# A change to a kernel

A Trainium2 kernel in raw Bass. Each change is traced through the code before it is run; then its result is given, and at the end why.

## The inputs

From the reference program:

~~~python
kernel_name = 'mk_perceiver_d1_seqx_r4_670a15'
~~~

The reference program's inputs, by name, type and shape:

~~~text
x: float32 [4, 256, 256]
ctx_1024: float32 [4, 4096, 256]
L0_xattn_w1_w: float32 [256, 256]
L0_xattn_w1_b: float32 [256]
L0_xattn_w2_w: float32 [256, 512]
L0_xattn_w2_b: float32 [256]
L0_attn_q_w: float32 [256, 256]
L0_attn_q_b: float32 [256]
L0_attn_k_w: float32 [256, 256]
L0_attn_k_b: float32 [256]
L0_attn_v_w: float32 [256, 256]
L0_attn_v_b: float32 [256]
L0_attn_o_w: float32 [256, 256]
L0_attn_o_b: float32 [256]
L0_ffn_gate_w: float32 [8, 256]
L0_ffn_wg: float32 [8, 1024, 256]
L0_ffn_wu: float32 [8, 1024, 256]
L0_ffn_wd: float32 [8, 256, 1024]
~~~

## The kernel

This version passes the check below. Parts that the changes do not touch are left out, as marked.

~~~python
import concourse.bass as bass
from concourse import mybir
from contextlib import ExitStack
F32 = mybir.dt.float32
F32R = mybir.dt.float32r
I32 = mybir.dt.int32
ALU = mybir.AluOpType
ACT = mybir.ActivationFunctionType
X_AXIS = mybir.AxisListType.X
P = 128
BATCH, NTOK, D = 4, 256, 256
KEYS = 4096
TOK = BATCH * NTOK
TILES = TOK // P
TPB = NTOK // P
DUOS = TILES // 2
DC = D // P
KT = KEYS // P
BANK = 512
TPG = BANK // P
CHUNKS = KEYS // BANK
PIECES = KEYS // BANK
PAIR = 2
PAIRS = KT // PAIR
HEADS, DH, WIN = 16, 16, 64
HPC = P // DH
SEEN = [P, P + WIN]
KEY0 = [0, P - WIN]
UNITS = [(t, hc) for t in range(2) for hc in range(DC)]
GROUPS = [HPC * (t + 1) // 4 for t, _ in UNITS]
GROUP0 = [sum(GROUPS[:u]) for u in range(len(UNITS))]
E, INNER, TOPK = 8, 1024, 2
IC = INNER // P
# ... lines 34 to 36 left out
SLOT_TILES = (TOK * TOPK + E * (P - 1)) // P
SLOTS = SLOT_TILES * P
ROW = D + 2
# ... lines 40 to 50 left out
def perceiver(nc, x, ctx, w1_w, w1_b, w2_w, w2_b, q_w, q_b, k_w, k_b, v_w, v_b, o_w, o_b,
              gate_w, wg, wu, wd, out):
    stack = ExitStack()
    with stack:
        def sb(name, cols, dt=F32):
            return stack.enter_context(nc.sbuf_tensor(name, [P, cols], dt))
        def sem(name):
            return stack.enter_context(nc.semaphore(name))
        wt_dram = nc.dram_tensor("turned_weights", [E, P, NMAT * MAT], F32).ap()
        xg_dram = nc.dram_tensor("rows_by_expert", [SLOTS, ROW], F32).ap()
# ... lines 61 to 75 left out
        xn_f, xnT_f, w1T_f, w1_nat, w2_nat, q_nat, k_nat, v_nat, o_nat = cut(
            region_s, [TILES * D, DC * TOK, DC * D, DC * D, DC * 2 * D, DC * D, DC * D, DC * D, DC * D])
        xn = xn_f.rearrange("p (t d) -> p t d", t=TILES)
        xnT = xnT_f.rearrange("p (c n) -> p c n", c=DC)
        w1T = w1T_f.rearrange("p (c n) -> p c n", c=DC)
        qT_f, kT_f, v_f, x2nT_f, sl0, sl1, sl2, sl3 = cut(region_a, [DC * TOK] * 4 + [HPC * P] * 2 + [HPC * NTOK] * 2)
        qT, kT, x2nT = [r.rearrange("p (c n) -> p c n", c=DC) for r in (qT_f, kT_f, x2nT_f)]
# ... lines 83 to 94 left out
        rows = [r.rearrange("p (t d) -> p t d", t=TILES) for r in (rows0, rows1)]
# ... lines 96 to 104 left out
        bfT_t = sb("bfT", DC * TOK)
        bfT = bfT_t[:, :].rearrange("p (c n) -> p c n", c=DC)
# ... lines 107 to 117 left out
        qwT = sb("qwT", DC * D)[:, :].rearrange("p (c n) -> p c n", c=DC)
        kwT = sb("kwT", DC * D)[:, :].rearrange("p (c n) -> p c n", c=DC)
        vwT = sb("vwT", DC * D)[:, :].rearrange("p (c n) -> p c n", c=DC)
        owT = sb("owT", DC * D)[:, :].rearrange("p (c n) -> p c n", c=DC)
        gwT = sb("gwT", DC * E)[:, :].rearrange("p (c e) -> p c e", c=DC)
        ident = sb("ident", P)
        no_row = sb("no_row", ROW)
# ... lines 125 to 130 left out
        qbc = sb("qb_cols", DC)
        kbc = sb("kb_cols", DC)
# ... lines 133 to 150 left out
        above_f, ties_f, cmp23_f = cut(region_w[:, 4 * MAT - 2048:4 * MAT], [TILES * E * E] * 2 + [SLOT_TILES * (E - 1)])
# ... lines 152 to 156 left out
        nth = [sb(f"choice{n}", TILES * E)[:, :].rearrange("p (t e) -> p t e", t=TILES) for n in range(TOPK)]
# ... lines 158 to 161 left out
        picked = [sb(f"picked{n}", TILES * E)[:, :].rearrange("p (t e) -> p t e", t=TILES) for n in range(TOPK)]
        psel = [sb(f"prob{n}", TILES) for n in range(TOPK)]
# ... lines 164 to 166 left out
        slotf = [sb(f"slotf{n}", TILES) for n in range(TOPK)]
        slot = [sb(f"slot{n}", TILES, I32) for n in range(TOPK)]
        before = sb("chosen_before", TILES * E)[:, :].rearrange("p (t e) -> p t e", t=TILES)
# ... lines 170 to 174 left out
        tileno = sb("tile_numbers", SLOT_TILES)
        owner_f = sb("owner_f", SLOT_TILES)
        owner = sb("owner", SLOT_TILES, I32)
        cmp23 = cmp23_f.rearrange("p (j e) -> p j e", j=SLOT_TILES)
        psum = stack.enter_context(nc.psum_tensor("psum", [P, 8 * BANK], F32))
        bank = [psum[:, n * BANK:(n + 1) * BANK] for n in range(8)]
        consts = sem("consts")
        pool_step = sem("pool_step")
        x_loaded = [sem(f"x_loaded{s}") for s in range(DUOS)]
        w1_loaded, w2_loaded, small_loaded, biases_loaded = sem("w1_loaded"), sem("w2_loaded"), sem("small_loaded"), sem("biases_loaded")
        zero_stored = sem("zero_stored")
# ... lines 186 to 190 left out
        setup_done, setup_act, setup_dve = sem("setup_done"), sem("setup_act"), sem("setup_dve")
# ... lines 192 to 196 left out
        max_ready, exp_done = sem("max_ready"), sem("exp_done")
        probs_turned, probsT_high, probsT_ready = sem("probs_turned"), sem("probsT_high"), sem("probsT_ready")
        pv_done = sem("pv_done")
# ... lines 200 to 206 stand in the diff
        inv_ready, normed = sem("inv_ready"), sem("normed")
        local_turned, localT_ready, localpv_done = sem("local_turned"), sem("localT_ready"), sem("localpv_done")
        heads_ready = sem("heads_ready")
        p2c_done = sem("p2c_done")
        p3_done, p3_act, logits_out = sem("p3_done"), sem("p3_act"), sem("logits_out")
        lm_ready, gate_exp = sem("lm_ready"), sem("gate_exp_done")
        chosen_ready, counts_done, ranks_done = sem("chosen_ready"), sem("counts_done"), sem("ranks_done")
        sums_ready = sem("sums_ready")
        rows_ready, probs_written = sem("rows_ready"), sem("probs_written")
        slots_ready, owner_ready = sem("slots_ready"), sem("owner_ready")
        scattered = sem("scattered")
        up_loaded = [sem(f"up_loaded{n}") for n in range(2)]
        down_loaded = [sem(f"down_loaded{n}") for n in range(2)]
        xg_loaded = [sem(f"xg_loaded{n}") for n in range(2)]
        xg_turned, xgT_high, xgT_ready = sem("xg_turned"), sem("xgT_high"), sem("xgT_ready")
        high_ready, low_ready = sem("high_ready"), sem("low_ready")
# ... lines 223 to 232 left out
        small = [(w1_nat.rearrange("p (c n) -> p c n", c=DC), w1_w.rearrange("(c p) n -> p c n", p=P)),
                 (w2_nat.rearrange("p (c n) -> p c n", c=DC), w2_w.rearrange("(c p) n -> p c n", p=P)),
                 (q_nat.rearrange("p (c n) -> p c n", c=DC), q_w.rearrange("(c p) n -> p c n", p=P)),
                 (k_nat.rearrange("p (c n) -> p c n", c=DC), k_w.rearrange("(c p) n -> p c n", p=P)),
                 (v_nat.rearrange("p (c n) -> p c n", c=DC), v_w.rearrange("(c p) n -> p c n", p=P)),
                 (o_nat.rearrange("p (c n) -> p c n", c=DC), o_w.rearrange("(c p) n -> p c n", p=P))]
        biases = [(b1c[:, :], w1_b.rearrange("(c p) -> p c", p=P)),
                 (b2r[:, :], w2_b.rearrange("(a n) -> a n", a=1).broadcast_to([P, D])),
                 (vbr[:, :], v_b.rearrange("(a n) -> a n", a=1).broadcast_to([P, D])),
                 (obr[:, :], o_b.rearrange("(a n) -> a n", a=1).broadcast_to([P, D])),
# ... lines 243 to 245 left out
        biases += [(cols[:, :], b.rearrange("(c p) -> p c", p=P)) for cols, b in ((qbc, q_b), (kbc, k_b))]
# ... lines 247 to 249 left out
        def _(sp):
            for s in range(DUOS):
                sp.dma_start(xr[:, 2 * s:2 * s + 2, :], x.rearrange("b (t p) d -> p (b t) d", p=P)[:, 2 * s:2 * s + 2, :]).then_inc(x_loaded[s], 16)
            for (dst, src), loaded in zip(small, (w1_loaded, w2_loaded) + (small_loaded,) * (len(small) - 2)):
                sp.dma_start(dst, src).then_inc(loaded, 16)
            def load_ctx(b, n, quarters):
                src = ctx[bass.ds(b, 1)].rearrange("a (p t) d -> p (a t) d", p=P)
                for q in quarters:
                    t = slice(q * KT // 4, (q + 1) * KT // 4)
                    sp.dma_start(ctx_sb[n][:, t, :], src[:, t, :]).then_inc(ctx_loaded[n][q], 16)
            def load_piece(b, k):
                e = b * EPB + k // NMAT
                m = k % NMAT
                if m < 2:
                    src = (wg, wu)[m][bass.ds(e, 1)].rearrange("a (c p) n -> p (a c) n", p=P)
                    dst = w_nat[k % 2].rearrange("p (c n) -> p c n", c=IC)
                else:
                    src = wd[bass.ds(e, 1)].rearrange("a (c p) n -> p (a c) n", p=P)
                    dst = w_nat[k % 2].rearrange("p (c n) -> p c n", c=DC)
                sp.dma_start(dst, src).then_inc(w_loaded[k % 2], 16)
            def store_piece(b, k):
                e = b * EPB + k // NMAT
                m = k % NMAT
                if k == WAITING:
                    sp.wait_ge(waiting_out, b * MATGROUPS + MATGROUPS)
                else:
                    sp.wait_ge(w_out, b * GPB_ACT + (k + 1 - (k > WAITING)) * MATGROUPS + FIRST)
                sp.dma_start(wt_dram[bass.ds(e, 1), :, m * MAT:(m + 1) * MAT].rearrange("a p n -> p (a n)"),
# ... lines 278 to 281 left out
            def two_batches(i, more):
                for n in range(2):
                    b = i * 2 + n
                    for k in range(PPB):
# ... lines 286 to 290 left out
                        if k < 4 and (n == 0 or more):
                            if k == 0:
                                sp.wait_ge(pv_done, b * PAIRS + FIRST)
                            load_ctx(b + 1, 1 - n, [k])
            with sp.Fori(0, BATCH // 2 - 1) as i:
                two_batches(i, True)
            two_batches(BATCH // 2 - 1, False)
            sp.wait_ge(owner_ready, 1)
            for n in range(2):
                sp.wait_ge(w_stored[n], 16 * E * NMAT // 2 + FIRST)
            def expert_rows(j):
                e = sp.value_load(owner[0:1, bass.ds(j, 1)], min_val=0, max_val=E - 1)
                return wt_dram[bass.ds(e, 1), :, :].rearrange("a p n -> p (a n)")
            def load_rows(j, n, waits):
                if waits:
                    sp.wait_ge(xgT_ready, j - 1)
                sp.dma_start(xg[n], xg_dram[bass.ds(j * P, P), :]).then_inc(xg_loaded[n], 16)
            def load_up(j, n, waits):
                rows = expert_rows(j)
                if waits:
                    sp.wait_ge(low_ready, (j - 1) * 4)
                sp.dma_start(w_up[n], rows[:, 0:2 * MAT]).then_inc(up_loaded[n], 16)
            def load_down(j, n, waits):
                rows = expert_rows(j)
                if waits:
                    sp.wait_ge(y_done, j - 1)
# ... lines 317 to 326 stand in the diff
            load_rows(3, 1, True)
            load_up(3, 1, True)
            load_down(2, 0, True)
            with sp.Fori(4, SLOT_TILES - 1, 2) as j2:
                load_rows(j2, 0, True)
                load_up(j2, 0, True)
                load_down(j2 - 1, 1, True)
                load_rows(j2 + 1, 1, True)
                load_up(j2 + 1, 1, True)
                load_down(j2, 0, True)
            load_rows(SLOT_TILES - 1, 0, True)
            load_up(SLOT_TILES - 1, 0, True)
            load_down(SLOT_TILES - 2, 1, True)
            load_down(SLOT_TILES - 1, 0, True)
            for n in range(2):
                sp.wait_ge(y_stored[n], 16 * ((SLOT_TILES + 1 - n) // 2))
            for t in range(TILES):
                sp.dma_start(y_of[:, t].rearrange("p k d -> p (k d)"),
                             y_dram[t * P * TOPK:(t + 1) * P * TOPK, :].rearrange("(p k) d -> p (k d)", k=TOPK)).then_inc(y_loaded[t], 16)
            for t in range(TILES):
                sp.wait_ge(out_ready, t + 1)
                sp.dma_start(out.rearrange("b (t p) d -> p (b t) d", p=P)[:, t, :], x3n[:, t, :]).then_inc(out_stored, 16)
            sp.wait_ge(out_stored, 16 * TILES)
        @block.gpsimd
        def _(pool):
# ... lines 352 to 354 left out
            nc.gpsimd.iota(no_row[:, D + 1:ROW], pattern=[[0, 1]], base=RESULTS, channel_multiplier=1,
# ... lines 356 to 372 left out
            nc.gpsimd.iota(tileno[:, :], pattern=[[1, SLOT_TILES]], base=0, channel_multiplier=0,
# ... lines 374 to 381 left out
                nc.gpsimd.affine_select(out=mask[t][:, :], in_=mask[t][:, :], compare_op=ALU.is_ge, fill=MASKED, base=WIN - t * P + KEY0[t],
                                        pattern=[[1, SEEN[t]]], channel_multiplier=-1).then_inc(consts, 1)
# ... lines 384 to 392 stand in the diff
                    if n == 0:
                        pool.wait_ge(scores_done, i * (2 * TPB * CHUNKS) + FIRST)
                        for m in range(2):
                            nc.gpsimd.tensor_copy(bf_hi[:, m], bfT[:, :, bass.ds(i * (2 * NTOK) + m * NTOK, NTOK)]).then_inc(queries_high, 1)
                    for g in range(0, PAIRS, 2):
# ... lines 398 to 403 left out
                        if g == 0 or g >= 4:
                            nc.gpsimd.tensor_tensor(pool_pause[:, g:g + 1], zeros[:, 0:1], zeros[:, 0:1], ALU.add)
                        nc.gpsimd.tensor_copy(val_hi[:, g % 4], ctx_sb[n][:, g * PAIR:(g + 1) * PAIR, :]).then_inc(val_high[0], 1)
            pool.wait_ge(pv_done, BATCH * PAIRS + FIRST)
# ... lines 408 to 413 stand in the diff
            pool.wait_ge(p2_act, 4 + 2 * DC)
            def local_queries(b, u):
                t, hc = UNITS[u]
                src = qT[:, hc, bass.ds(b * NTOK + t * P, P)].rearrange("p (a n) -> p a n", a=1).broadcast_to([P, HPC, P])
                own = head_rows[:, :].rearrange("p (h a) -> p h a", a=1).broadcast_to([P, HPC, P])
                nc.gpsimd.tensor_tensor(q_own[u % 2], src, own, ALU.mult).then_inc(q_ready, 1)
            def local_norm(b, u):
                t = UNITS[u][0]
                pool.wait_ge(inv_ready, b * len(UNITS) + u + 1)
                part = local[u][:, :, KEY0[t]:KEY0[t] + SEEN[t]]
                nc.gpsimd.tensor_tensor(part, part, hinv[:, u, :].rearrange("p (h a) -> p h a", a=1).broadcast_to([P, HPC, SEEN[t]]),
# ... lines 425 to 441 left out
            for n in range(TOPK):
                nc.gpsimd.iota(rows[n][:, :, D + 1], pattern=[[P * TOPK, TILES]], base=n, channel_multiplier=TOPK,
                               allow_small_or_imprecise_dtypes=True).then_inc(rows_ready, 1)
            pool.wait_ge(rows_ready, TOPK + 2)
            pool.wait_ge(probs_written, TOPK)
            pool.wait_ge(zero_stored, 16)
            for n in range(TOPK):
                pool.wait_ge(slots_ready, n + 1)
                for t in range(TILES):
                    pool.indirect_dma_start(
                        out=xg_dram, out_offset=bass.IndirectOffsetOnAxis(ap=slot[n][:, t:t + 1], axis=0),
                        in_=rows[n][:, t, :], in_offset=None).then_inc(scattered, 16)
            def store_results(j, n, before):
                pool.wait_ge(y_ready, j + 1)
                if before is not None:
                    pool.wait_ge(y_stored[1 - n], before)
                if j is not 0:
                    pool.wait_ge(paused, j)
                nc.gpsimd.tensor_tensor(pool_pause[:, 0:1], zeros[:, 0:1], zeros[:, 0:1], ALU.add).then_inc(paused, 1)
                pool.indirect_dma_start(
                    out=y_dram, out_offset=bass.IndirectOffsetOnAxis(ap=target[n][:, :], axis=0),
                    in_=yt[n], in_offset=None).then_inc(y_stored[n], 16)
            store_results(0, 0, None)
            store_results(1, 1, 16)
            with pool.Fori(2, SLOT_TILES - 1, 2) as j2:
                for n in range(2):
                    store_results(j2 + n, n, j2 * 8 + n * 16)
            store_results(SLOT_TILES - 1, 0, SLOT_TILES // 2 * 16)
        @block.scalar
        def _(act):
            def deviation(k, s):
                two = slice(2 * s, 2 * s + 2)
                act.wait_ge(var_ready, k * DUOS + s + 1)
                nc.scalar.activation(sd[:, two], mv[:, two, 1], ACT.Sqrt, bias=eps_c[:, :]).then_inc(sd_ready, 1)
            def turned_norm(k, dst, banks, done, at, out):
                deviation(k, 0)
                for s in range(DUOS):
                    if s + 1 < DUOS:
                        deviation(k, s + 1)
                    act.wait_ge(done, at + s)
                    copy(dst[:, :, 2 * s * P:(2 * s + 2) * P], bank[banks[s]].rearrange("p (c n) -> p c n", c=DC)).then_inc(out, 1)
            def copy(dst, src):
                return nc.scalar.activation(dst, src, ACT.Copy)
            with nc.allow_non_contiguous_dma(reason="a few small columns, once"):
                for dst, src in biases:
                    act.dma_start(dst, src).then_inc(biases_loaded, 16)
            act.wait_ge(consts, N_CONST)
            nc.scalar.activation(act_pause[:, :], zeros[:, 0:1], ACT.Sqrt)
            for s, dst in enumerate((w1T, w2T[:, 0:DC, :], w2T[:, DC:2 * DC, :])):
# ... lines 491 to 507 stand in the diff
                    b = i * 2 + n
                    def expert_out(g):
# ... lines 510 to 513 left out
                        copy(w_turn[k % 2][:, (g % MATGROUPS) * BANK:(g % MATGROUPS + 1) * BANK], bank[4 + g % 2]).then_inc(w_out, 1)
                    def ctx_out(ch):
                        for c in range(DC):
# ... lines 517 to 521 left out
                            copy(ctxT_hi[:, ch % 2, c, :], bank[c]).then_inc(ctxT_high, 1)
                    def probs(k):
                        for t in range(TPB):
                            part = scores[t][:, k * (KEYS // PIECES):(k + 1) * (KEYS // PIECES)]
                            nc.scalar.activation(part, part, ACT.Exp, bias=nmax[:, t:t + 1],
                                                 accum_out=lpart[:, t, k:k + 1]).then_inc(exp_done, 1)
                    def values_high(g):
                        if g >= 4:
                            act.wait_ge(pv_done, b * PAIRS + g - 3 + FIRST)
                        copy(val_hi[:, g % 4], ctx_sb[n][:, g * PAIR:(g + 1) * PAIR, :]).then_inc(val_high[1], 1)
# ... lines 532 to 542 left out
                    for g in range(PAIRS):
                        act.wait_ge(probs_turned, b * PAIRS + g + 1 + FIRST)
                        act.wait_ge(pv_done, b * PAIRS + max(g - 1, 0) + FIRST)
                        copy(pT_hi[:, g % 2], bank[g % 2].rearrange("p (k n) -> p k n", k=PAIR)).then_inc(probsT_high, 1)
                        if g % 2 == 0 and g // 2 + 2 < PIECES:
                            probs(g // 2 + 2)
                        elif g % 2 == 1 and g + 2 < PAIRS:
                            values_high(g + 2)
# ... lines 551 to 561 stand in the diff
                act.wait_ge(bias_ready, b * len(UNITS) + u + 1)
                for h in range(HPC):
                    part = local[u][:, h, KEY0[t]:KEY0[t] + SEEN[t]]
                    last = nc.scalar.activation(part, part, ACT.Exp, bias=hbias[:, u, h:h + 1], scale=float(DH) ** -0.5,
# ... lines 566 to 576 left out
            turned_norm(2, x3nT, range(DUOS), p3_done, 1, p3_act)
            for half in range(2):
                t = slice(half * TPG, (half + 1) * TPG)
                copy(rows[1][:, t, 0:D], x3n[:, t, :]).then_inc(rows_ready, 1)
# ... lines 581 to 583 left out
            def group_of(j, n, g):
                return w_up[n].rearrange("p (m c n) -> p m c n", m=2, c=DC)[:, g // 2, :, g % 2 * BANK:(g % 2 + 1) * BANK]
            def high(j, n, g):
                copy(w_hi[:, g % 3], group_of(j, n, g)).then_inc(high_ready, 1)
            def tile_step(j, n, first=False, last=False):
# ... lines 589 to 592 left out
                nc.scalar.activation(silu[n][:, 0:BANK], bank[0], ACT.Silu).then_inc(silu_ready, 1)
                act.wait_ge(g_done, j * 2 + 2)
                nc.scalar.activation(silu[n][:, BANK:INNER], bank[1], ACT.Silu).then_inc(silu_ready, 1)
# ... lines 596 to 602 left out
            def tile_hidT(j, n):
                for half in range(2):
                    act.wait_ge(hid_turned, j * 2 + half + 1)
                    copy(hidT[n][:, half * BANK:(half + 1) * BANK], bank[4 + half]).then_inc(hidT_ready, 1)
# ... lines 607 to 610 left out
            with act.Fori(1, SLOT_TILES - 2, 2) as j2:
                tile_step(j2, 1)
                tile_step(j2 + 1, 0)
            tile_step(SLOT_TILES - 2, 1)
            tile_step(SLOT_TILES - 1, 0, last=True)
            tile_hidT(SLOT_TILES - 1, 0)
        @block.vector
        def _(dve):
            step = [0]
            def then(ins):
                step[0] += 1
                ins.then_inc(dve_step, 1)
                dve.wait_ge(dve_step, step[0])
            def statistics(k, s):
# ... lines 625 to 627 left out
                then(last)
# ... lines 629 to 631 left out
            def normalise(k, s, dst):
                two = slice(2 * s, 2 * s + 2)
                dve.wait_ge(sd_ready, k * DUOS + s + 1)
                then(nc.vector.reciprocal(rstd[:, two], sd[:, two]))
                for t in range(2 * s, 2 * s + 2):
                    nc.vector.tensor_scalar(dst[:, t, :], xr[:, t, :], mv[:, t, 0:1], rstd[:, t:t + 1],
                                            ALU.subtract, ALU.mult).then_inc(xn_ready, 1)
            def layer_norm(k, dst, before):
                for s in range(DUOS):
                    before(s)
                    statistics(k, s)
                    if s > 0:
                        normalise(k, s - 1, dst)
# ... lines 645 to 653 stand in the diff
                                        ALU.add).then_inc(setup_dve, 1)
            step_at = step[0]
            PER = 2
            with dve.Fori(0, BATCH // 2) as i:
                for n in range(2):
# ... lines 659 to 669 left out
                    if n == 0:
                        for m in range(2):
                            dve.wait_ge(queries_high, i * 2 + m + 1)
                            nc.vector.tensor_tensor(bf_lo[:, m], bfT[:, :, bass.ds(i * (2 * NTOK) + m * NTOK, NTOK)],
                                                    bf_hi[:, m].bitcast(F32), ALU.subtract).then_inc(queries_ready, 1)
                    for ch in range(CHUNKS):
                        if ch + 1 < CHUNKS:
                            ctx_low(ch + 1)
                        for t in range(TPB):
                            dve.wait_ge(scores_done, b * (CHUNKS * TPB) + (ch * TPB + t + 1) + FIRST)
                            nc.vector.tensor_scalar(scores[t][:, ch * BANK:(ch + 1) * BANK], bank[2 + t], 1.0, LOWEST, ALU.mult, ALU.max,
# ... lines 681 to 684 left out
                    def waiting_piece(g):
# ... lines 686 to 689 left out
                        nc.vector.tensor_copy(w_turn[WAITING % 2][:, g * BANK:(g + 1) * BANK], bank[4 + at % 2]).then_inc(waiting_out, 1)
# ... lines 691 to 709 left out
                    then_b(nc.vector.tensor_reduce(lsum[:, :], lpart, axis=X_AXIS, op=ALU.add), 1)
# ... lines 711 to 716 left out
                    for t in range(TPB):
                        part = xr[:, bass.ds(b * TPB + t, 1), :].rearrange("p a d -> p (a d)")
                        last = nc.vector.scalar_tensor_tensor(out=part, in0=bank[6][:, t * D:(t + 1) * D], scalar=linv[:, t:t + 1], in1=part,
                                                              op0=ALU.mult, op1=ALU.add)
                    last.then_inc(x1_ready, 1)
            step[0] += BATCH * PER
            dve.wait_ge(x1_ready, BATCH + FIRST)
            dve.wait_ge(probs_turned, BATCH * PAIRS + FIRST)
            layer_norm(1, x2n, lambda s: None)
# ... lines 726 to 732 stand in the diff
            dve.wait_ge(p2_dve, 4)
            dve.wait_ge(zeroed, 1 + DC)
            def local_values(b):
                dve.wait_ge(localpv_done, b * len(UNITS) + FIRST)
                for t in range(TPB):
                    dst = v_own[:, t].rearrange("p c (h n) -> p (c h) n", h=HPC)[:, :, 0:DH]
                    last = nc.vector.tensor_copy(dst, v_tok[:, bass.ds(b * TPB + t, 1), :].rearrange("p a (h n) -> p (a h) n", n=DH))
                last.then_inc(v_ready, 1)
            def local_max(b, u):
# ... lines 742 to 745 left out
                for h in range(HPC):
                    at = (u * HPC * P if t == 0 else 0) + h * wide
                    last = nc.vector.tensor_tensor_reduce(
                        out=local[u][:, h, KEY0[t]:KEY0[t] + SEEN[t]], in0=psum[:, at:at + SEEN[t]], in1=mask[t][:, :],
                        scale=1.0, scalar=LOWEST, op0=ALU.add, op1=ALU.max, accum_out=hmax[:, u, h:h + 1])
# ... lines 751 to 761 left out
            def local_out(b, u):
                t, hc = UNITS[u]
                dve.wait_ge(localpv_done, b * len(UNITS) + u + 1 + FIRST)
                nc.vector.tensor_copy(headsT[:, hc, bass.ds(b * NTOK + t * P, P)], bank[6 + u % 2][:, 0:P]).then_inc(heads_ready, 1)
# ... lines 766 to 783 left out
            def output(s):
                dve.wait_ge(p2c_done, s + 1)
                part = xr[:, 2 * s:2 * s + 2, :]
                then(nc.vector.tensor_tensor(part, part, bank[s].rearrange("p (t d) -> p t d", t=2), ALU.add))
            layer_norm(2, x3n, output)
            dve.wait_ge(p3_done, 5)
            then(nc.vector.tensor_copy(lo, bank[4][:, 0:TILES * E].rearrange("p (t e) -> p t e", t=TILES)))
            def over_e(col):
                return col.rearrange("p (t a) -> p t a", a=1).broadcast_to([P, TILES, E])
            then(nc.vector.tensor_reduce(lmax[:, :], lo, axis=X_AXIS, op=ALU.max))
            nc.vector.tensor_tensor(ex, lo, over_e(lmax[:, :]), ALU.subtract).then_inc(lm_ready, 1)
            other = lo.rearrange("p t (a f) -> p t a f", a=1).broadcast_to([P, TILES, E, E])
            own = lo.rearrange("p t (e a) -> p t e a", a=1).broadcast_to([P, TILES, E, E])
            nc.vector.tensor_tensor(above, other, own, ALU.is_gt)
            then(nc.vector.tensor_tensor(ties, other, own, ALU.is_equal))
# ... lines 799 to 803 left out
            nc.vector.tensor_scalar(chosen, place, float(TOPK) - 0.5, None, ALU.is_lt).then_inc(chosen_ready, 1)
# ... lines 805 to 809 left out
            nc.vector.tensor_reduce(csum[:, :], chosen.rearrange("p t e -> p e t"), axis=X_AXIS, op=ALU.add).then_inc(sums_ready, 1)
# ... lines 811 to 820 left out
            for n in range(TOPK):
                nc.vector.tensor_tensor(rows[n][:, :, D], psel[n][:, :], ginv[:, :], ALU.mult).then_inc(probs_written, 1)
# ... lines 823 to 837 left out
            then(nc.vector.tensor_tensor(cmp23, tileno[:, :].rearrange("p (j a) -> p j a", a=1).broadcast_to([P, SLOT_TILES, E - 1]),
                                         first[:, 1:E].rearrange("p (a e) -> p a e", a=1).broadcast_to([P, SLOT_TILES, E - 1]), ALU.is_ge))
            then(nc.vector.tensor_reduce(owner_f[:, :], cmp23, axis=X_AXIS, op=ALU.add))
            nc.vector.tensor_copy(owner[:, :], owner_f[:, :]).then_inc(owner_ready, 1)
            def tile_xgT(j, n):
                dve.wait_ge(xg_turned, j + 1)
                nc.vector.tensor_copy(way[n][:, :], xg[n][:, D:ROW])
# ... lines 845 to 847 left out
            def low(n, g, count):
                dve.wait_ge(high_ready, count)
                whole = w_up[n].rearrange("p (m c n) -> p m c n", m=2, c=DC)[:, g // 2, :, g % 2 * BANK:(g % 2 + 1) * BANK]
                nc.vector.tensor_tensor(w_lo[:, g % 3], whole, w_hi[:, g % 3].bitcast(F32), ALU.subtract).then_inc(low_ready, 1)
            def tile_hid(j, n):
                for half in range(2):
                    dve.wait_ge(silu_ready, j * 2 + half + 1)
                    dve.wait_ge(u_done, j * 2 + half + 1)
                    cols = slice(half * BANK, (half + 1) * BANK)
                    last = nc.vector.tensor_tensor(hid[n][:, cols], silu[n][:, cols], bank[2 + half], ALU.mult)
# ... lines 858 to 882 left out
            with dve.Fori(3, SLOT_TILES - 2, 2) as j2:
                tile_step(j2, 1)
                tile_step(j2 + 1, 0)
            tile_step(SLOT_TILES - 2, 1)
            tile_step(SLOT_TILES - 1, 0, last=True)
            then(tile_way(SLOT_TILES - 1, 0, 16 * (SLOT_TILES // 2)))
            tile_y(SLOT_TILES - 1, 0)
            for t in range(TILES):
                dve.wait_ge(y_loaded[t], 16)
                then(nc.vector.tensor_tensor(x3n[:, t, :], y_of[:, t, 0, :], y_of[:, t, 1, :], ALU.add))
                nc.vector.tensor_tensor(x3n[:, t, :], x3n[:, t, :], xr[:, t, :], ALU.add).then_inc(out_ready, 1)
        @block.tensor
        def _(pe):
            def turn(dst, src):
                return nc.tensor.transpose(dst, src, ident[0:src.shape[0], 0:src.shape[0]])
            def turn_two(k, s, src, dst):
                pe.wait_ge(xn_ready, k * TILES + 2 * s + 2)
                for c in range(DC):
                    for t in range(2):
                        last = turn(dst[:, (c * 2 + t) * P:(c * 2 + t + 1) * P], src[:, 2 * s + t, c * P:(c + 1) * P])
                return last
            pe.wait_ge(consts, N_CONST)
            def turn_weight(nat, width, f0, s):
# ... lines 906 to 937 stand in the diff
                    def turn_ctx(ch):
                        if ch % 2 == 0:
                            pe.wait_ge(ctx_loaded[n][ch // 2], i * 16 + 16)
                        for c in range(DC):
# ... lines 942 to 945 left out
                            for k in range(TPG):
                                last = turn(bank[c][:, k * P:(k + 1) * P], ctx_sb[n][:, ch * TPG + k, c * P:(c + 1) * P])
                            last.then_inc(ctx_turned, 1)
                    def score(ch):
# ... lines 950 to 952 left out
                        for t in range(TPB):
                            pe.wait_ge(scores_out, b * (TPB * CHUNKS) + max(ch - 1, 0) * TPB + (t + 1 if ch else 0) + FIRST)
                            for c in range(DC):
                                for m, (q, k) in enumerate(((bf_lo, ctxT_hi), (bf_hi, ctxT_lo), (bf_hi, ctxT_hi))):
# ... lines 957 to 959 left out
                    def turn_expert(g):
# ... lines 961 to 967 left out
                        for q in range(TPG):
# ... lines 969 to 973 left out
                            last = turn(bank[4 + g % 2][:, q * P:(q + 1) * P], src)
# ... lines 975 to 984 left out
                    def turn_probs(g):
# ... lines 986 to 991 left out
                        for k in range(PAIR):
                            for t in range(TPB):
                                at = k * NTOK + t * P
                                last = turn(bank[g % 2][:, at:at + P], scores[t][:, (g * PAIR + k) * P:(g * PAIR + k + 1) * P])
                        last.then_inc(probs_turned, 1)
                    def weigh(g):
# ... lines 998 to 1001 left out
                        for k in range(PAIR):
                            for c in range(DC):
                                for m, (v, p) in enumerate(((val_lo, pT_hi), (val_hi, pT_lo), (val_hi, pT_hi))):
# ... lines 1005 to 1018 left out
                            last = nc.tensor.matmul(bank[6][:, t * D:(t + 1) * D], oT[:, c, t * P:(t + 1) * P], w2T[:, DC + c, :],
                                                    start=c == 0, stop=c == DC - 1)
# ... lines 1021 to 1038 stand in the diff
                for t in range(2):
# ... lines 1040 to 1046 stand in the diff
            def local_score(b, u):
                t, hc = UNITS[u]
                pe.wait_ge(q_ready, b * len(UNITS) + u + 1)
                pe.wait_ge(row_max, b * len(UNITS) + u + FIRST)
                for h in range(HPC):
                    at = u * HPC * P + h * P if t == 0 else h * NTOK
                    last = nc.tensor.matmul(psum[:, at:at + SEEN[t]], q_own[u % 2][:, h, :],
                                            kT[:, hc, bass.ds(b * NTOK + KEY0[t], SEEN[t])], start=True, stop=True)
                last.then_inc(local_done, 1)
            def local_turn(b, u, g):
# ... lines 1057 to 1059 left out
                for k in range(TPG):
                    h, kt = (g * TPG + k) // tiles, k % tiles
                    last = turn(bank[4 + at % 2][:, k * P:(k + 1) * P], local[u][:, h, kt * P:(kt + 1) * P])
                last.then_inc(local_turned, 1)
            def local_weigh(b, u):
                t, hc = UNITS[u]
# ... lines 1066 to 1069 left out
                for g in range(GROUPS[u]):
                    pe.wait_ge(localT_ready, b * sum(GROUPS) + GROUP0[u] + g + 1 + FIRST)
                    for k in range(TPG):
                        h, kt = (g * TPG + k) // tiles, k % tiles
                        last = nc.tensor.matmul(bank[6 + u % 2][:, 0:P], v_own[:, kt, hc, h * P:(h + 1) * P], pT[:, (GROUP0[u] + g) % 4, k, :],
# ... lines 1075 to 1092 left out
            for s in range(4):
                for t in range(2):
                    for c in range(DC):
                        last = nc.tensor.matmul(bank[s][:, t * D:(t + 1) * D], headsT[:, c, (2 * s + t) * P:(2 * s + t + 1) * P],
                                                owT[:, c, :], start=c == 0, stop=c == DC - 1)
# ... lines 1098 to 1105 left out
            for s in range(DUOS):
# ... lines 1107 to 1109 left out
            last = logits(DUOS - 1)
# ... lines 1111 to 1191 left out
~~~

## The check

Each version is built for the chip and then run in the instruction-level simulator with its race detector on. The run must end, and the outputs must be finite and agree with the reference within bounds. A version can fail by a data race, a semaphore race, a deadlock, NaN or inf, wrong values, a read of memory that it has not written, or a refusal by the build. The simulator fills memory that was never written with NaN and refuses most reads of bytes that still belong to an earlier tile.

## Change 1, to the kernel above

~~~diff
--- before.py
+++ after.py
@@ -200,7 +200,7 @@
         w_turned, w_out, waiting_out = sem("w_turned"), sem("w_out"), sem("waiting_out")
         oT_ready = sem("oT_ready")
         fused_done, x1_ready = sem("fused_done"), sem("x1_ready")
-        p2_done, p2_act, p2_dve = sem("p2_done"), sem("p2_act"), sem("p2_dve")
+        p2_done, proj_done, p2_act, p2_dve = sem("p2_done"), sem("proj_done"), sem("p2_act"), sem("p2_dve")
         zeroed = sem("zeroed")
         q_ready, v_ready = sem("q_ready"), sem("v_ready")
         local_done, row_max, bias_ready, local_exp = sem("local_done"), sem("row_max"), sem("bias_ready"), sem("local_exp")
@@ -317,10 +317,11 @@
                 sp.dma_start(w_down[n], rows[:, 2 * MAT:3 * MAT]).then_inc(down_loaded[n], 16)
             load_up(0, 0, False)
             load_down(0, 0, False)
+            sp.wait_ge(scattered, 16 * TOPK * TILES // 2)
+            load_up(1, 1, False)
             sp.wait_ge(scattered, 16 * TOPK * TILES)
             for n in range(2):
                 load_rows(n, n, False)
-            load_up(1, 1, False)
             load_down(1, 1, False)
             load_rows(2, 0, True)
             load_up(2, 0, True)
@@ -384,9 +385,7 @@
             nc.gpsimd.affine_select(out=head_rows[:, :], in_=head_rows[:, :], compare_op=ALU.is_ge, fill=0.0, base=DH - 1,
                                     pattern=[[DH, HPC]], channel_multiplier=-1).then_inc(consts, 1)
             pool.wait_ge(consts, N_CONST)
-            pool.dma_start(xg_dram.rearrange("(t p) d -> p t d", p=P),
-                           no_row[:, :].rearrange("p (a d) -> p a d", a=1).broadcast_to([P, SLOT_TILES, ROW])).then_inc(zero_stored, 16)
-            pool.wait_ge(setup_act, 15)
+            pool.wait_ge(setup_act, 11)
             with pool.Fori(0, BATCH // 2) as i:
                 for n in range(2):
                     b = i * 2 + n
@@ -408,6 +407,8 @@
             pool.wait_ge(w_turned, BATCH * GPB + FIRST)
             for n in range(2):
                 pool.wait_ge(w_stored[n], 16 * E * NMAT // 2 + FIRST)
+            pool.dma_start(xg_dram.rearrange("(t p) d -> p t d", p=P),
+                           no_row[:, :].rearrange("p (a d) -> p a d", a=1).broadcast_to([P, SLOT_TILES, ROW])).then_inc(zero_stored, 16)
             nc.gpsimd.memset(v_own_f, 0.0).then_inc(zeroed, 1)
             for hc in range(DC):
                 nc.gpsimd.memset(local[DC + hc][:, :, 0:KEY0[1]], 0.0).then_inc(zeroed, 1)
@@ -491,17 +492,17 @@
                 act.wait_ge(setup_done, s + 1)
                 copy(dst, bank[s].rearrange("p (c n) -> p c n", c=DC)).then_inc(setup_act, 1)
             turned_norm(0, xnT, range(3, 7), setup_done, 4, setup_act)
-            for s, dst in enumerate((qwT, kwT, vwT, owT)):
-                act.wait_ge(setup_done, 8 + s)
-                copy(dst, bank[(7 + s) % 8].rearrange("p (c n) -> p c n", c=DC)).then_inc(setup_act, 1)
             act.wait_ge(biases_loaded, 16 * len(biases))
             nc.scalar.activation(b1c[:, :], b1c[:, :], ACT.Copy, scale=float(D) ** -0.5).then_inc(b1_scaled, 1)
             act.wait_ge(b1_scaled, 1)
             for s in range(4):
-                act.wait_ge(setup_done, 12 + s)
+                act.wait_ge(setup_done, 8 + s)
                 kc, half = s // 2, s % 2
-                nc.scalar.activation(bfT[:, kc, half * BANK:(half + 1) * BANK], bank[3 + s], ACT.Identity,
+                nc.scalar.activation(bfT[:, kc, half * BANK:(half + 1) * BANK], bank[(2, 7, 0, 1)[s]], ACT.Identity,
                                      bias=b1c[:, kc:kc + 1], scale=float(D) ** -0.5).then_inc(setup_act, 1)
+            for s, dst in enumerate((qwT, kwT, vwT, owT)):
+                act.wait_ge(setup_done, 16 + s)
+                copy(dst, bank[(2, 7, 3, 4)[s]].rearrange("p (c n) -> p c n", c=DC)).then_inc(setup_act, 1)
             nc.scalar.activation(act_pause[:, :], zeros[:, 0:1], ACT.Exp)
             with act.Fori(0, BATCH // 2) as i:
                 for n in range(2):
@@ -551,11 +552,10 @@
                     for g in range(BESIDE * CHUNKS + MATGROUPS, GPB):
                         expert_out(g)
             turned_norm(1, x2nT, range(DUOS), p2_done, 1, p2_act)
-            for s in range(4, 4 + 4 * DC):
-                act.wait_ge(p2_done, s + 1)
-                dst, bias = ((qT, qbc), (kT, kbc))[(s - 4) // (2 * DC)]
-                c, half = (s - 4) // 2 % DC, s % 2
-                nc.scalar.activation(dst[:, c, half * BANK:(half + 1) * BANK], bank[s % 8], ACT.Identity,
+            for s in range(4 * DC):
+                act.wait_ge(proj_done, s + 1)
+                half, (dst, bias), c = s // (2 * DC), ((qT, qbc), (kT, kbc))[s // DC % 2], s % DC
+                nc.scalar.activation(dst[:, c, half * BANK:(half + 1) * BANK], bank[(4 + s) % 8], ACT.Identity,
                                      bias=bias[:, c:c + 1]).then_inc(p2_act, 1)
             def local_softmax(b, u):
                 t = UNITS[u][0]
@@ -645,9 +645,9 @@
                 normalise(k, DUOS - 1, dst)
             layer_norm(0, xn, lambda s: dve.wait_ge(x_loaded[s], 16))
             for s in range(4):
-                dve.wait_ge(setup_done, 16 + s)
+                dve.wait_ge(setup_done, 12 + s)
                 part = xr[:, 2 * s:2 * s + 2, :]
-                then(nc.vector.tensor_tensor(part, part, bank[(7, 2, 3, 4)[s]].rearrange("p (t d) -> p t d", t=2), ALU.add))
+                then(nc.vector.tensor_tensor(part, part, bank[3 + s].rearrange("p (t d) -> p t d", t=2), ALU.add))
                 if s == 0:
                     dve.wait_ge(biases_loaded, 16 * len(biases))
                 nc.vector.tensor_tensor(part, part, b2r[:, :].rearrange("p (a d) -> p a d", a=1).broadcast_to([P, 2, D]),
@@ -726,7 +726,7 @@
             dve.wait_ge(xn_ready, 2 * TILES)
             then(nc.vector.tensor_tensor(xr, xr, obr[:, :].rearrange("p (a d) -> p a d", a=1).broadcast_to([P, TILES, D]), ALU.add))
             for s in range(4):
-                dve.wait_ge(p2_done, 4 + 4 * DC + s + 1)
+                dve.wait_ge(proj_done, 4 * DC + s + 1)
                 nc.vector.tensor_tensor(v_tok[:, 2 * s:2 * s + 2, :], bank[(4 + 4 * DC + s) % 8].rearrange("p (t d) -> p t d", t=2),
                                         vbr[:, :].rearrange("p (a d) -> p a d", a=1).broadcast_to([P, 2, D]),
                                         ALU.add).then_inc(p2_dve, 1)
@@ -906,32 +906,33 @@
                 w = nat.rearrange("p (c n) -> p c n", c=DC)
                 for f in range(2):
                     for o in range(DC):
-                        last = turn(bank[s % 8][:, (f * DC + o) * P:(f * DC + o + 1) * P], w[:, o, (f0 + f) * P:(f0 + f + 1) * P])
+                        last = turn(bank[s][:, (f * DC + o) * P:(f * DC + o + 1) * P], w[:, o, (f0 + f) * P:(f0 + f + 1) * P])
                 return last
             for s, (nat, width, f0, loaded) in enumerate(((w1_nat, D, 0, w1_loaded), (w2_nat, 2 * D, 0, w2_loaded), (w2_nat, 2 * D, DC, w2_loaded))):
                 pe.wait_ge(loaded, 16)
                 turn_weight(nat, width, f0, s).then_inc(setup_done, 1)
             for s in range(DUOS):
                 turn_two(0, s, xn, bank[3 + s]).then_inc(setup_done, 1)
-            pe.wait_ge(small_loaded, 16 * (len(small) - 2))
-            for s, nat in enumerate((q_nat, k_nat, v_nat, o_nat)):
-                if s > 0:
-                    pe.wait_ge(setup_act, s)
-                turn_weight(nat, D, 0, 7 + s).then_inc(setup_done, 1)
             pe.wait_ge(setup_act, 7)
             for s in range(4):
                 kc, half = s // 2, s % 2
                 for c in range(DC):
-                    last = nc.tensor.matmul(bank[3 + s], w1T[:, c, kc * P:(kc + 1) * P], xnT[:, c, half * BANK:(half + 1) * BANK],
+                    last = nc.tensor.matmul(bank[(2, 7, 0, 1)[s]], w1T[:, c, kc * P:(kc + 1) * P], xnT[:, c, half * BANK:(half + 1) * BANK],
                                             start=c == 0, stop=c == DC - 1)
                 last.then_inc(setup_done, 1)
-            for s, (to, free) in enumerate(((7, 8), (2, 11), (3, 12), (4, 13))):
-                pe.wait_ge(setup_act, free)
+            for s in range(4):
                 for t in range(2):
                     for c in range(DC):
-                        last = nc.tensor.matmul(bank[to][:, t * D:(t + 1) * D], xnT[:, c, (2 * s + t) * P:(2 * s + t + 1) * P],
+                        last = nc.tensor.matmul(bank[3 + s][:, t * D:(t + 1) * D], xnT[:, c, (2 * s + t) * P:(2 * s + t + 1) * P],
                                                 w2T[:, c, :], start=c == 0, stop=c == DC - 1)
                 last.then_inc(setup_done, 1)
+            pe.wait_ge(small_loaded, 16 * (len(small) - 2))
+            pe.wait_ge(setup_act, 9)
+            for s, nat in enumerate((q_nat, k_nat, v_nat, o_nat)):
+                if s >= 2:
+                    pe.wait_ge(setup_dve, s - 1)
+                turn_weight(nat, D, 0, (2, 7, 3, 4)[s]).then_inc(setup_done, 1)
+            pe.wait_ge(setup_act, 15)
             with pe.Fori(0, BATCH // 2) as i:
                 for n in range(2):
                     b = i * 2 + n
@@ -1021,18 +1022,22 @@
                     last.then_inc(fused_done, 1)
             pe.wait_ge(x1_ready, BATCH + FIRST)
             pe.wait_ge(w_out, BATCH * GPB_ACT + FIRST)
+            def project(s):
+                half, w, hc = s // (2 * DC), (qwT, kwT)[s // DC % 2], s % DC
+                if s >= 4:
+                    pe.wait_ge(p2_act, s - 3)
+                for c in range(DC):
+                    last = nc.tensor.matmul(bank[(4 + s) % 8], w[:, c, hc * P:(hc + 1) * P], x2nT[:, c, half * BANK:(half + 1) * BANK],
+                                            start=c == 0, stop=c == DC - 1)
+                last.then_inc(proj_done, 1)
             for s in range(DUOS):
                 turn_two(1, s, x2n, bank[s]).then_inc(p2_done, 1)
+                if s >= 1:
+                    pe.wait_ge(p2_act, 2)
+                    project(s - 1)
             pe.wait_ge(p2_act, 4)
-            for s in range(4, 4 + 4 * DC):
-                w = (qwT, kwT)[(s - 4) // (2 * DC)]
-                hc, half = (s - 4) // 2 % DC, s % 2
-                if s >= 8:
-                    pe.wait_ge(p2_act, s - 7)
-                for c in range(DC):
-                    last = nc.tensor.matmul(bank[s % 8], w[:, c, hc * P:(hc + 1) * P], x2nT[:, c, half * BANK:(half + 1) * BANK],
-                                            start=c == 0, stop=c == DC - 1)
-                last.then_inc(p2_done, 1)
+            for s in range(DUOS - 1, 4 * DC):
+                project(s)
             for s in range(4):
                 at = 4 + 4 * DC + s
                 pe.wait_ge(p2_act, at - 7)
@@ -1040,7 +1045,7 @@
                     for c in range(DC):
                         last = nc.tensor.matmul(bank[at % 8][:, t * D:(t + 1) * D], x2nT[:, c, (2 * s + t) * P:(2 * s + t + 1) * P],
                                                 vwT[:, c, :], start=c == 0, stop=c == DC - 1)
-                last.then_inc(p2_done, 1)
+                last.then_inc(proj_done, 1)
             pe.wait_ge(p2_act, 4 + 4 * DC)
             pe.wait_ge(p2_dve, 4)
             pe.wait_ge(zeroed, 1 + DC)
~~~

### Trace

1. Inventory, in diff order.
 - A semaphore `proj_done` is added.
 - SP: `load_up(1, 1, False)` moves before the full `scattered` wait, behind a new wait at `16 * TOPK * TILES // 2`. It touches `w_up[1]`, `wt_dram` and `up_loaded[1]`.
 - Pool: the `xg_dram` fill from `no_row` leaves setup, and the `setup_act` wait drops from 15 to 11.
 - Pool: the fill reappears after the `w_stored` waits.
 - ACT: bfT is evacuated from banks (2,7,0,1) at setup_done 8..11, and the weights from banks (2,7,3,4) at 16..19.
 - ACT: the projections use `proj_done`, ordered by half and then by q/k.
 - DVE: the setup residual adds use banks 3..6 at 12..15, and the v adds wait on `proj_done`.
 - PE: setup is reordered, `project(s)` is interleaved with the turns, and v increments `proj_done`.

2. Setup counts. PE increments setup_done for three weight turns (1..3) and four xn turns (4..7). Then come four bfT matmuls (8..11), four w2 matmuls (12..15) and four weight turns (16..19).
 - ACT waits s+1, then 4+s, then 8+s, then 16+s. Its setup_act values are 1..3, 4..7, 8..11 and 12..15.
 - DVE waits 12+s. All four consumers agree with the producer.

3. Setup banks. PE waits setup_act 7 before bfT. Banks 0, 1, 2 (acts 1..3) and 3..6 (acts 4..7) are then free, and bank 7 is unused.
 - The w2 products go to banks 3..6, free at that same wait.
 - Weight turn s=0 uses bank 2 and s=1 bank 7. Their bfT readers are acts 8 and 9, and `pe.wait_ge(setup_act, 9)` covers both.
 - Turn s=2 uses bank 3 after setup_dve 1, and s=3 bank 4 after setup_dve 2. The DVE read of the bank is followed by `then(...)` before the add that increments, so the bank read has completed.
 - `bank[s]` without `% 8` gets 0..2 and 2,7,3,4, all legal.

4. Could the setup cycle? ACT runs the bfT evacuations before the weight copies, and PE issues them in that order. ACT's `biases_loaded` wait depends only on its own DMAs. DVE's adds need 12..15, which PE reaches with no wait on DVE. No cycle.

5. Entry to the batch loop. PE waits setup_act 15, so banks 0, 1, 2, 7, 3 and 4 are released by ACT. Banks 5 and 6 are still read by DVE for setup_dve 3 and 4, and PE has waited only to 2.
 - PE's first score products need `bf_lo` and the low context, which DVE writes after the setup adds. DVE is strict FIFO by the Trainium skill's "TensorE: Matmul & The Clock Gate".
 - The exact waits in `score` and `turn_expert` are left out, so this closes only as far as the dataflow shows.

6. Does Pool's lower wait of 11 expose `bfT`? Its `bf_hi` copy reads bfT, whose four writes are setup_act 8..11, so that read is covered. Whether `val_hi` or `bf_hi` overlays xnT or a natural weight is in omitted lines. This remains an unseen risk.

7. The `xg_dram` fill. `no_row` is complete at `pool.wait_ge(consts, N_CONST)`. The fill now sits before the scatters in Pool's program, and `pool.wait_ge(zero_stored, 16)` still stands before the first scatter. One DMA of 16 meets it, and SP's reads of xg_dram stay behind scattered 256. Ordered.

8. Projection trips.
 - PE turns s=0 into bank 0 and s=1 into bank 1, then waits p2_act 2. ACT reaches 2 from p2_done 1 and 2, so PE is not stuck.
 - project(0): half 0, qwT, hc 0, bank 4, reads x2nT columns 0:512. Copies s=0 and s=1 wrote exactly those.
 - project(1) follows turn 2 and project(2) follows turn 3, both half 0. ACT meanwhile writes columns 512 and up, disjoint from the reads.
 - After p2_act 4 comes project(3), bank 7, half 0, then 4..7 with half 1 and banks 0..3. The waits are s-3 = 1..4, and ACT's bank-0..3 reads are acts 1..4.
 - ACT decodes half, q/k and c by the same formula and waits proj_done s+1.

9. V products. `at` = 12..15, banks 4..7, wait at-7 = 5..8. The readers of projections 0..3 are p2_act 5..8. proj_done becomes 9..12, and DVE waits `4 * DC + s + 1` = 9..12. Matched. Banks 4..7 are now entered earlier, but `x1_ready` and `w_out` are waited before the turns.

10. Does Pool's unchanged `p2_act, 4 + 2 * DC` = 8 still protect qT? Acts 5..8 formerly wrote all of qT. Now they write qT and kT of half 0, and qT half 1 is acts 9 and 10.
 - Batches 0 and 1 read columns 0:512, which are written.
 - Batches 2 and 3 read half 1. `q_own[u % 2]` has two slots, so reuse has to follow PE's local scores, and those start after PE's `p2_act, 4 + 4 * DC` = 12. The reuse wait itself is in omitted lines, but the slots force it in code that passes. By batch 2 the half is written.

11. The new SP wait. The value is 16*2*8//2 = 128. Pool issues eight scatters for n=0 and, after `slots_ready` 2, eight for n=1, each `.then_inc(scattered, 16)`. Nothing between them waits on `scattered`. `slots_ready` is DVE's semaphore and says nothing about the completion of the first eight.

12. Can 128 be met otherwise than by the first eight? With up to sixteen DMAs in flight, increments of n=1 scatters may count toward 128 while an n=0 scatter is unfinished. The Trainium skill's "DMA: Bandwidth & Descriptors" says intermediate values do not tell which bytes landed, that two DMAs in flight sharing one semaphore can satisfy a wait early, and that DMAs through one queue are not completion-ordered. The old wait at 256 was the full total and unambiguous. The new one is met by differing sets of increments.

13. Is the pattern harmless elsewhere? Printed waits on shared semaphores are totals (`small_loaded`, `biases_loaded`, `out_stored`). `store_results` orders its DMAs through `y_stored[1 - n]`. No printed wait orders the sixteen scatters. The half value suggests that `w_up[1]` may overlay `rows[0]`, which would add a data race, but the cuts are unseen. `owner` is safe behind `owner_ready`, and `wt_dram` behind `w_stored`.

14. Weighing. The counts and banks of setup and projection close. The remaining unseen risks include overlays behind the lowered setup wait and under `w_up[1]`. The strongest fault is `sp.wait_ge(scattered, 16 * TOPK * TILES // 2)`, an intermediate wait on a semaphore raised by unordered in-flight DMAs. The forecast is that the race detector reports a semaphore race there.

Verdict before the run: it fails with a semaphore race (chance of passing: 14 in 100).

### Result

The version failed with a semaphore race.

~~~text
SemaphoreRace: SP (I-195) waits for semaphore $184 scattered >= 128, which can be met by Pool (I-730) (incremented it to 16), Pool (I-733) (incremented it to 32), Pool (I-736) (incremented it to 48), Pool (I-739) (incremented it to 64), Pool (I-742) (incremented it to 80), Pool (I-745) (incremented it to 96), Pool (I-748) (incremented it to 112), Pool (I-751) (incremented it to 128) and also by Pool (I-755) (incremented it to 144), Pool (I-758) (incremented it to 160), Pool (I-761) (incremented it to 176), Pool (I-764) (incremented it to 192), Pool (I-767) (incremented it to 208), Pool (I-770) (incremented it to 224), Pool (I-773) (incremented it to 240), Pool (I-776) (incremented it to 256): on hardware the wait may pass after either.
~~~

## Trying a fix

Step 12 found it: SP's wait for `scattered` >= 128 may count Pool's n=1 increments, listed as 144 to 256, in place of n=0's 16 to 128. Pool must issue n=1 only after all eight n=0 completions; the total of 256 stays.

~~~diff
--- before.py
+++ after.py
@@ -448,4 +448,6 @@
             pool.wait_ge(zero_stored, 16)
             for n in range(TOPK):
+                if n == 1:
+                    pool.wait_ge(scattered, 16 * TILES)
                 pool.wait_ge(slots_ready, n + 1)
                 for t in range(TILES):
~~~

Eight scatters give exactly 128 before Pool can issue the ninth, so both waits at 128 count only the first half, and later increments follow those counted. Pool waits only for DMAs already issued, so no cycle arises, and waits for 256 keep their meaning. The remaining risk is a second fault hidden in left-out lines: likely an overlay under `w_up[1]`, or banks 5 and 6 at the batch loop. Chance of passing: 80 in 100.

The patched version passed the check.

The run confirms that the extra Pool wait removes the semaphore race and that nothing else in the change fails the check; the patched version was not run on a chip. The patch cures the fault but adds more order than needed: the two groups of scatters can no longer overlap. "Pool must issue n=1 only after" is too strong, since a semaphore raised by `n=0` alone would also serve. The overlays the forecast feared, a guess at left-out lines, raised no report.

## Why change 1 failed

The rule is that an increment which a wait did not count is safe when it is ordered after that wait, or after the increments that it counted. The Trainium skill's "DMA: Bandwidth & Descriptors" supplies the other half: an intermediate value does not tell which bytes landed. Before the change, `load_up(1, 1, False)` stood behind the total of all sixteen scatters, which leaves nothing uncounted.

A chip's wait could likewise pass early. Whether data would suffer depends on which bytes `load_up(1, 1, False)` overwrites. The cuts for `w_up` and `rows` are not printed, so harm is unclear (not run).

The trace in hindsight. Steps 11 and 12 decided it, with the right cause.

Step 2's "All four consumers" is a miscount: the waits on `setup_done` come in five groups, four on ACT and one on DVE, and all five agree with PE's increments.

Step 4 is false in "which PE reaches with no wait on DVE". `turn_two` waits `xn_ready` at 2, 4, 6 and 8, which DVE raises in `normalise`. DVE does so before its setup adds, so there is still no cycle.

Step 13 is too broad in "Printed waits on shared semaphores are totals": the waits on `y_stored[1 - n]` in `store_results` and on `ctx_loaded[n][ch // 2]` at `i * 16 + 16` are at partial counts. The `y_stored` waits are unambiguous because each store waits for the one before it.

Steps 5, 6, 10 and 13 rested partly on left-out lines: the `score` waits, the overlays, the `q_own` reuse wait and the guess that `w_up[1]` overlays `rows[0]`. Step 11's owner of `slots_ready` is also unprinted. The patched version keeps the reordered setup and projections and the 11 wait, so the check accepts them. It keeps `load_up(1, 1, False)` behind all eight `n=0` scatters, and the data race guessed in step 13 did not appear there.

To carry over. When a wait counts only part of a semaphore's increments, check whether each uncounted increment is ordered after that wait or after the increments that it counts; if it is ordered after neither and may be counted in place of one of them, the partial count does not show which of them happened.
